# A change to a kernel

A Trainium2 kernel in raw Bass. Each change is traced through the code before it is run; then its result is given, and at the end why.

## The inputs

From the reference program:

~~~python
kernel_name = 'mk_conv_preact_d4_conv_nhwc64_r2_b68665'
~~~

The reference program's inputs, by name, type and shape:

~~~text
x: float32 [1, 256, 256, 32]
L0_conv_src_mask: int32 [1, 256]
L0_conv_norm_scale: float32 [32]
L0_conv_norm_bias: float32 [32]
L0_conv_Wl: float32 [32, 64]
L0_conv_bl: float32 [64]
L0_conv_Wr: float32 [32, 64]
L0_conv_br: float32 [64]
L0_conv_Wlg: float32 [32, 64]
L0_conv_blg: float32 [64]
L0_conv_Wrg: float32 [32, 64]
L0_conv_brg: float32 [64]
L0_conv_Wog: float32 [32, 64]
L0_conv_bog: float32 [64]
L0_conv_out_norm_scale: float32 [64]
L0_conv_out_norm_bias: float32 [64]
L0_conv_Wo: float32 [64, 32]
L0_conv_bo: float32 [32]
L1_conv_src_mask: int32 [1, 256]
L1_conv_norm_scale: float32 [32]
L1_conv_norm_bias: float32 [32]
L1_conv_Wl: float32 [32, 64]
L1_conv_bl: float32 [64]
L1_conv_Wr: float32 [32, 64]
L1_conv_br: float32 [64]
L1_conv_Wlg: float32 [32, 64]
L1_conv_blg: float32 [64]
L1_conv_Wrg: float32 [32, 64]
L1_conv_brg: float32 [64]
L1_conv_Wog: float32 [32, 64]
L1_conv_bog: float32 [64]
L1_conv_out_norm_scale: float32 [64]
L1_conv_out_norm_bias: float32 [64]
L1_conv_Wo: float32 [64, 32]
L1_conv_bo: float32 [32]
L2_conv_src_mask: int32 [1, 256]
L2_conv_norm_scale: float32 [32]
L2_conv_norm_bias: float32 [32]
L2_conv_Wl: float32 [32, 64]
L2_conv_bl: float32 [64]
L2_conv_Wr: float32 [32, 64]
L2_conv_br: float32 [64]
L2_conv_Wlg: float32 [32, 64]
L2_conv_blg: float32 [64]
L2_conv_Wrg: float32 [32, 64]
L2_conv_brg: float32 [64]
L2_conv_Wog: float32 [32, 64]
L2_conv_bog: float32 [64]
L2_conv_out_norm_scale: float32 [64]
L2_conv_out_norm_bias: float32 [64]
L2_conv_Wo: float32 [64, 32]
L2_conv_bo: float32 [32]
L3_conv_W_in: float32 [32, 128]
L3_conv_conv_w: float32 [64, 4]
L3_conv_conv_b: float32 [64]
L3_conv_W_x: float32 [64, 34]
L3_conv_W_dt: float32 [2, 64]
L3_conv_b_dt: float32 [64]
L3_conv_A_log: float32 [64, 16]
L3_conv_D_skip: float32 [64]
L3_conv_W_out: float32 [64, 32]
~~~

## The kernel

This version passes the check below. Parts that the changes do not touch are left out, as marked.

~~~python
from contextlib import ExitStack
import concourse.bass as bass
from concourse import mybir
P = 128
F32 = mybir.dt.float32
BF16 = mybir.dt.bfloat16
I32 = mybir.dt.int32
ALU = mybir.AluOpType
ACT = mybir.ActivationFunctionType
def mamba_layer(nc, shared, dt_dram, out):
    T, N = out.shape[2], out.shape[1]
    DM = 32
    D = 64
# ... lines 14 to 19 left out
    W = 2 * HALF
    DG = 8
# ... lines 22 to 25 left out
    with ExitStack() as ctx:
# ... lines 27 to 55 left out
        hs = sb("hs", [P, H_RING, W])
# ... lines 57 to 60 left out
        py = [ps(f"py{q}", [P, HALF]) for q in range(2)]
# ... lines 62 to 175 left out
        def half(q):
            return slice(q * HALF, (q + 1) * HALF)
        with nc.Block() as block:
            @block.tensor
            def _(pe):
                def pre(k, par, op):
# ... lines 182 to 200 left out
                    else:
# ... lines 202 to 204 left out
                        for n in range(2):
                            rows = slice(D * n, D * n + D)
                            nc.tensor.matmul(misc[n][:, :], w_bc[rows, b, :], act[par][rows, half(q)],
                                             start=True, stop=True).then_inc(misc_ready[n], 1)
                def sum_states(k, par, s):
                    g = S * k + s
                    q, dg = divmod(s, DG)
                    if dg == 0:
# ... lines 213 to 217 left out
                        nc.tensor.matmul(py[q][:, :], w_skip[:, :], act[par][:, half(q)], start=True, stop=False,
                                         skip_group_check=True)
# ... lines 220 to 224 left out
                def steps(k, par, s, first, last):
# ... lines 226 to 235 left out
                    for n in range(2):
                        rows = slice(D * n, D * n + D)
# ... lines 238 to 252 left out
            def _(a):
                a.preload_act_table_set("natural_log_exp_and_others")
                a.wait_ge(shared.x_in, shared.X_LOADS)
                def pre(k, par, op):
                    if op in ("xg0", "xg1"):
                        q = int(op[2])
                        rows = slice(2 * DM * q, 2 * DM * q + 2 * DM)
# ... lines 260 to 342 left out
                def steps(k, par, s, first, last):
# ... lines 344 to 356 left out
            def _(v):
                def gate(k, par, q):
# ... lines 359 to 369 left out
                def steps(k, par, s, first, last):
# ... lines 371 to 383 left out
                def post(k, par, op):
                    if op == "gate1":
                        gate(k, par, 1)
                    else:
# ... lines 388 to 390 left out
                        nc.vector.tensor_tensor(fin[:, :].rearrange("p (n t) -> p n t", n=SUB),
                                                py[1][:, :].rearrange("p (n t) -> p n t", n=SUB),
                                                xm[:, :, bass.ds(SUB * k, SUB)].rearrange("p t n -> p n t"),
                                                ALU.add).then_inc(fin_done, 1)
                schedule(v, "vector", pre, steps, post)
            @block.gpsimd
            def _(g_):
                def steps(k, par, s, first, last):
                    g = S * k + s
                    q, dg = divmod(s, DG)
                    if dg == 0:
                        g_.wait_ge(misc_used[0], use(k, f"cq{q}") + 1)
                        g_.wait_ge(misc_used[1], use(k, f"cq{q}") + 1)
                    g_.wait_ge(h_ready, g + 1)
                    nc.gpsimd.tensor_tensor(hs[:, s % H_RING, :], hs[:, s % H_RING, :], cs[q][:, :],
                                            ALU.mult).then_inc(hc_ready, 1)
                def pre(k, par, op):
# ... lines 408 to 410 left out
                    if op[:-1] == "loss":
                        g_.wait_ge(sp_act_done, k + 1)
                        nc.gpsimd.tensor_tensor(sp_v[:, cols], sp_v[:, cols], sp_u[:, cols], ALU.subtract).then_inc(sp_loss, 1)
                    elif op[:-1] == "log":
                        g_.wait_ge(sp_loss, i)
                        nc.gpsimd.tensor_tensor(dt[:, cols], dt[:, cols], sp_v[:, cols], ALU.subtract).then_inc(sp_log, 1)
                    elif op[:-1] == "dt":
                        g_.wait_ge(sp_log, i)
                        g_.wait_ge(sp_relu, k + 1)
                        nc.gpsimd.tensor_tensor(dt[:, cols], dt[:, cols], sp_x[:, cols], ALU.add).then_inc(dt_ready, 1)
                    else:
                        g_.wait_ge(dt_ready, i)
                        nc.gpsimd.tensor_tensor(dtx[par][:, cols], dt[:, cols], act[par][:, cols], ALU.mult).then_inc(dtx_ready, 1)
                schedule(g_, "gpsimd", pre, steps, lambda *_: None)
            @block.sync
            def _(sp):
                def steps(k, par, s, first, last):
# ... lines 428 to 433 left out
                    rows = dt_dram[par, q, DG * dg:DG * dg + DG, :, :].rearrange("d n c -> d (n c)")
# ... lines 435 to 440 left out
C = 32
HID = 64
BAND = 4
TAPS_B = 2 * BAND + 1
UNIT = 512
HALFROWS = 32
UNITS = 16
LAYERS = 3
TRI_W = ("w_r", "w_rg", "w_l", "w_lg", "w_og")
DIAG = HALFROWS * TAPS_B
# ... lines 451 to 454 left out
def triangle_layers(nc, w, scratch, x3, shared):
    left_dram, corner_dram, r_dram, v_dram = scratch
    T_RING, G_RING, SQ_RING, W_RING = 6, 4, 4, 3
    with ExitStack() as ctx:
# ... lines 459 to 468 left out
        gate = sb("gate", [P, G_RING, UNIT])
        sq = sb("sq", [P, SQ_RING, UNIT])
# ... lines 471 to 476 left out
        var1, var3 = sb("var1", [P, 2, 32]), sb("var3", [P, 4, 32])
        sel1, sel3 = sb("sel1", [P, 2, P]), sb("sel3", [P, 4, P])
        mats = {n: sb(n, [P, P]) for n in TRI_W}
        w_r, w_rg, w_l, w_lg, w_og = (mats[n] for n in TRI_W)
        w_o, w_ob = (sb(n, [P, 2 * C]) for n in ("w_o", "w_ob"))
        vec32, vec64, small = sb("vec32", [P, 3]), sb("vec64", [P, 7]), sb("small", [P, 14])
# ... lines 483 to 486 left out
        bank = [ctx.enter_context(nc.psum_tensor(f"t_bank{i}", [P, UNIT], F32)) for i in range(8)]
        flat = rwin[:, :, :].rearrange("p s k -> p (s k)")
        xd, sd, sl = (flat[:, 2 * DIAG * i:2 * DIAG * (i + 1)].rearrange("p (w d) -> p w d", w=2) for i in range(3))
        left = flat[:, 6 * DIAG:10 * DIAG].rearrange("p (q d) -> p q d", q=4)
# ... lines 491 to 495 left out
        def x_unit(n):
            o = BAND + n * UNIT
            return xc[:, o:o + UNIT]
        def xn_unit(n):
            return xn[:, n * UNIT:(n + 1) * UNIT]
        def first_row(n, g):
            return P * (n // UNITS) + HALFROWS * g + 2 * (n % UNITS)
        def pair(t, p):
            return t[2 * C * p:2 * C * p + 2 * C]
        A3 = list(range(2 * UNITS))
        BLOCKS1 = [list(range(8 * b, 8 * b + 8)) for b in range(4)]
        BLOCKS3 = [list(range(a, b)) for a, b in ((0, 8), (8, 14), (14, 22), (22, 28), (28, 32))]
        A3_STEP = [44 + n if n < 14 else 46 + n for n in A3]
# ... lines 509 to 522 stand in the diff
                steps[s]["left"].append(part)
            for k in range(3):
                steps[14 + k]["lt"].append(k)
            at = 0
# ... lines 527 to 537 stand in the diff
            for t, s in enumerate(where):
                steps[s]["band"].append(t)
            while not any(steps[-1].values()):
                steps.pop()
            return steps
        STEPS = plan()
        tile_step = {t: s for s, st in enumerate(STEPS) for t in st["band"]}
# ... lines 545 to 551 stand in the diff
            filled = [0] * 8
            use, at = {}, {}
            tiles, gates, squares, blocks = 0, 0, 0, 0
            release = {}
            last_tile, last_gate = {}, {}
# ... lines 557 to 559 left out
            def fill(b, key):
                filled[b] += 1
                use[key] = filled[b]
# ... lines 563 to 570 left out
            def take_gate(key):
# ... lines 572 to 574 left out
                at[key] = slot
                release[key] = last_gate.get(slot)
                last_gate[slot] = key
            def take_square(key):
                nonlocal squares
                at[key] = squares
                squares += 1
            for l in range(LAYERS):
                for b, what in ((0, "mean"), (1, "dev"), (3, "bias"), (2, "shift")):
# ... lines 584 to 592 stand in the diff
                        for i in range(2):
                            if part == 0:
                                fill(2 + i, (l, "ldiag", i))
                            elif part == 1:
                                fill(4 + i, (l, "lvar", i))
                            elif part < 4:
                                fill(2 + i, (l, "lval", part - 2, i))
                                fill(4 + i, (l, "lgate", part - 2, i))
                    for k in st["lt"]:
                        fill(1, (l, "lt", k))
                    for n in st["a3"]:
                        for p in range(2):
# ... lines 605 to 610 stand in the diff
                        for p in range(2):
                            fill(4 + p, (l, "gate", n, p))
                            take_gate((l, "sig", n, p))
                    for n in st["val1"]:
                        for p in range(2):
                            fill(2 + p, (l, "val", n, p))
                            stores[take_tile((l, "r", n, p))] += 32
                            use[l, "stored", n, p] = stores[at[l, "r", n, p]]
                        use[l, "stores", n] = tuple(stores)
                    for n in st["v1"]:
                        take_square((l, "sq1", n))
                    for n in st["v3"]:
                        for p in range(2):
# ... lines 624 to 632 stand in the diff
                    for b in st["root3"]:
                        blocks += 1
                        use[l, "root3", b] = (blocks, at[l, "sq3", BLOCKS3[b][-1], 1] + 1)
                for n in A3:
                    for p in range(2):
                        key = (l, "v", n, p)
                        loads[take_tile(key)] += 32
                        use[l, "loaded", n, p] = loads[at[key]]
                for q in range(TILES // 2):
                    slot = chunks % W_RING
                    chunks += 1
                    at[l, "chunk", q] = slot
# ... lines 645 to 650 left out
        use, at, release = numbering()
        last_chunk = TILES // 2 - 1
        full = [sem(f"full{i}") for i in range(8)]
        free = [sem(f"free{i}") for i in range(8)]
# ... lines 655 to 673 left out
        def tile_free(eng, key):
# ... lines 675 to 677 left out
            l, kind, n, p = before
            if kind == "r":
                eng.wait_ge(tile_stored[at[before]], use[l, "stored", n, p])
            else:
                eng.wait_ge(full[2], use[l, "y1", n])
        with nc.Block() as block:
            @block.sync
            def _(sp):
# ... lines 686 to 719 left out
                def store_window(l, q):
                    slot = at[l, "chunk", q]
                    t = 2 * q + 1
                    for tt in (t - 1, t):
                        sp.wait_ge(free[band_bank(tt)], use[l, "band", tt])
# ... lines 725 to 735 left out
                def store_x(n):
                    sp.wait_ge(x_done, 2 * UNITS * (LAYERS - 1) + n + 1)
                    for g in range(4):
                        row = first_row(n, g)
                        sp.dma_start(x3[:, row:row + 2, :].rearrange("c r k -> c (r k)"),
                                     x_unit(n)[C * g:C * g + C, :]).then_inc(x_stored[n // UNITS], 16)
# ... lines 742 to 745 left out
                def store_left(l, q):
                    if q == 0:
                        sp.wait_ge(free[1], use[l, "lt", 2])
# ... lines 749 to 764 left out
                def load_left(l, first):
                    if first == 0:
                        sp.wait_ge(l_stored, 16 * L_STORES * (l + 1))
                    for w_ in range(2):
                        for t in range(first, first + 3):
                            count = len(range(t, P, TAPS_B))
                            o = ((w_ * WIN_B + t) * 2 * TAPS_B + (TAPS_B - t) % TAPS_B) * HID
                            sp.dma_start(lc[t:P:TAPS_B, w_, :, :].rearrange("p d h -> p (d h)"),
                                         bass.AP(left_dram.tensor, left_dram.offset + o,
                                                 [[2 * TAPS_B * TAPS_B * HID, count], [1, TAPS_B * HID]])).then_inc(lc_loaded, 16)
                for l in range(LAYERS):
                    if l > 0:
                        sp.wait_ge(full[3], use[l - 1, "y2", 2 * UNITS - 1])
                        sp.wait_ge(free[3], use[l - 1, "y2", 2 * UNITS - 1])
                    for dst, name in layer_loads:
                        sp.dma_start(dst[tuple(slice(None) for _ in dst.shape)], w[f"l{l}_{name}"]).then_inc(w_loaded, 16)
                    for s, st in enumerate(STEPS):
# ... lines 782 to 794 left out
                        if l == LAYERS - 1:
                            if s == 60:
                                t = TILES - 1
                                sp.wait_ge(full[band_bank(t)], use[l, "band", t])
                                for dst, name in shared.weights:
                                    sp.dma_start(dst[tuple(slice(None) for _ in dst.shape)], w[name]).then_inc(shared.w_in, 16)
                            for n in st["bc3"]:
                                store_x(n)
                                if n == 15:
                                    sp.wait_ge(x_stored[0], 16 * 4 * UNITS)
# ... lines 805 to 810 left out
                sp.wait_ge(x_stored[1], 16 * 4 * UNITS)
# ... lines 812 to 815 left out
            def _(pe):
                def wait_bank(b, key):
                    if use[key] > 1:
                        pe.wait_ge(free[b], use[key] - 1)
# ... lines 820 to 859 left out
                def turn_left(l, k):
                    if k == 0:
                        pe.wait_ge(l_masked, 3 * l + 3)
                    wait_bank(1, (l, "lt", k))
# ... lines 864 to 869 left out
                def rstd_rows(l, kind, n):
                    b, i = (in_block1 if kind == "root1" else in_block3)[n]
                    pe.wait_ge(rstd_done, use[l, kind, b][0])
                    return rstd[:, use[l, kind, b][0] % 2, :], i
                def band(l, t):
# ... lines 875 to 880 left out
                    wait_bank(b, (l, "band", t))
                    for e in range(2):
                        h = 2 * j + e
                        m = nc.tensor.matmul(bank[b][:, e * COLS:(e + 1) * COLS], lwin[:, slot, LROW * h + BAND:LROW * h + BAND + P],
                                             rwin[:, slot, h * COLS:(h + 1) * COLS], start=(e == 0), stop=True, skip_group_check=True)
                    m.then_inc(full[b], 1)
                def project(l, kind, n, mat, first):
                    for p in range(2):
                        wait_bank(first + p, (l, kind, n, p))
                    for g in range(4):
                        hs = g % 2 ^ n % 2
                        m = nc.tensor.matmul(bank[first + g // 2][HID * hs:HID * hs + HID, :],
                                             mat[C * g:C * g + C, HID * (g % 2):HID * (g % 2) + HID],
# ... lines 894 to 899 stand in the diff
                pe.wait_ge(consts, 16 * len(const_loads))
                for l in range(LAYERS):
                    prepare(l)
                    pe.wait_ge(w_scaled, l + 1)
                    for st in STEPS:
# ... lines 905 to 919 stand in the diff
                        for part in st["left"]:
# ... lines 921 to 946 stand in the diff
                        for n in st["v1"]:
                            b, i = in_block1[n]
# ... lines 949 to 980 stand in the diff
                    a.dma_start(dst[tuple(slice(None) for _ in dst.shape)], w[name]).then_inc(consts, 16)
                LOGS, SIGS = "natural_log_exp_and_others", "sigmoid_and_others"
                loaded_set = [None]
                def tables(name):
# ... lines 985 to 987 left out
                def norm_root(l):
                    tables(LOGS)
                    a.wait_ge(full[1], use[l, "dev"])
                    if l == 0:
                        a.wait_ge(zeroed, 2)
                    nc.scalar.activation(gn_scale[:, :], bank[1][:, 0:1], ACT.Ln, bias=eps[:, 0:1]).then_inc(free[1], 1)
                    a.wait_ge(free[1], use[l, "dev"])
                    nc.scalar.activation(gn_scale[:, :], gn_scale[:, :], ACT.Exp, scale=-0.5).then_inc(gn_rs, 1)
                last_bc = {}
                for l in range(LAYERS):
                    for kind, bc, blocks in (("root1", "bc1", BLOCKS1), ("root3", "bc3", BLOCKS3)):
                        for b, blk in enumerate(blocks):
                            last_bc[use[l, kind, b][0]] = use[l, bc, blk[-1]]
                def root(l, kind, b, rows):
                    k, squares = use[l, kind, b]
                    tables(LOGS)
                    a.wait_ge(var_done, squares)
                    if k > 2:
                        a.wait_ge(full[7], last_bc[k - 2])
                    nc.scalar.activation(rstd[0:rows, k % 2, :], bank[6][0:rows, :], ACT.Ln, bias=eps[0:rows, 1:2]).then_inc(log_done, 1)
                    a.wait_ge(log_done, k)
                    nc.scalar.activation(rstd[0:rows, k % 2, :], rstd[0:rows, k % 2, :], ACT.Exp, scale=-0.5).then_inc(rstd_done, 1)
                def left_side(l, part):
                    for w_ in range(2) if part == 0 else ():
                        a.wait_ge(full[2 + w_], use[l, "ldiag", w_])
                        nc.scalar.activation(xd[:, w_, :], bank[2 + w_][:, 0:DIAG], ACT.Identity, bias=norm_b[:, 0:1])
# ... lines 1014 to 1027 left out
                def gate_free(key):
# ... lines 1029 to 1031 left out
                    l, kind, n, p = before
                    if kind == "sig":
                        a.wait_ge(free[2 + p], use[l, "val", n, p])
                    else:
                        a.wait_ge(full[3], use[l, "y2", n])
                for l in range(LAYERS):
                    norm_root(l)
                    a.wait_ge(bias_done, l + 1)
                    for st in STEPS:
# ... lines 1041 to 1044 left out
                        for n in st["a1"]:
                            a.wait_ge(full[0], use[l, "c1", n])
                            if l > 0:
                                a.wait_ge(x_done, 2 * UNITS * (l - 1) + n + 1)
                            nc.scalar.activation(xn_unit(n), bank[0][:, :], ACT.Identity, bias=norm_b[:, 0:1]).then_inc(free[0], 1)
                        for part in st["left"]:
                            left_side(l, part)
                        for k in st["lt"]:
                            d0, d1 = 4 * k, min(4 * k + 4, TAPS_B)
                            a.wait_ge(full[1], use[l, "lt", k])
                            nc.scalar.copy(left_t[:, :, d0:d1, :].rearrange("p f d h -> p d f h"),
                                           bank[1][:, 0:P * (d1 - d0)].rearrange("p (d f h) -> p d f h", f=2, h=HID)
                                           ).then_inc(free[1], 1)
                        for n in st["a3"]:
                            tables(SIGS)
                            for p in range(2):
                                q = at[l, "sq3", n, p]
# ... lines 1062 to 1067 stand in the diff
                                nc.scalar.activation(gate[:, at[key], :], bank[4 + p][:, :], ACT.Sigmoid, bias=bias[:, 4:5]).then_inc(free[4 + p], 1)
                        for n in st["gate1"]:
                            tables(SIGS)
                            for p in range(2):
                                key = (l, "sig", n, p)
# ... lines 1073 to 1079 stand in the diff
            def _(v):
                nc.vector.memset(zeros, 0.0).then_inc(zeroed, 1)
                nc.vector.memset(xc[:, 0:BAND], 0.0)
                nc.vector.memset(xc[:, BAND + 2 * HALFROWS * COLS:], 0.0)
                nc.vector.memset(eps[:, 0:1], 1e-5)
                nc.vector.memset(eps[:, 1:2], 1e-6).then_inc(zeroed, 1)
                for part in range(4):
                    v.wait_ge(x_loaded[part], 64)
                    for n in range(8 * part, 8 * part + 8):
                        m = nc.vector.bn_stats(stats[:, n, :], x_unit(n))
                m.then_inc(gn_mid, 1)
                def prepare(l):
# ... lines 1092 to 1098 left out
                    nc.vector.scalar_tensor_tensor(group_dev[:, 1:2], group_dev[:, 0:1], group_dev[:, 0:1],
                                                   mean_var[:, 1:2], ALU.mult, ALU.add).then_inc(stat_done, 1)
                    v.wait_ge(consts, 16 * len(const_loads))
                    v.wait_ge(gn_rs, l + 1)
                    nc.vector.tensor_scalar(norm_w[:, :], center32[:, :], gn_scale[:, 0:1], None, ALU.mult).then_inc(gn_out, 1)
                    v.wait_ge(w_loaded, ALL_W * (l + 1))
                    v.wait_ge(full[3], use[l, "bias"])
                    nc.vector.tensor_tensor(bias[:, :], bank[3][:, 0:5], vec64[:, 0:5], ALU.add).then_inc(free[3], 1)
                    v.wait_ge(full[2], use[l, "shift"])
                    nc.vector.tensor_scalar(norm_b[:, :], bank[2][:, 0:1], -1.0, None, ALU.mult).then_inc(free[2], 1)
# ... lines 1109 to 1114 left out
                    nc.vector.tensor_scalar(w_ob[:, :], w_o[:, :], vec64[:, 6:7], None, ALU.mult).then_inc(mask_done, 1)
                    v.wait_ge(mask_done, l + 1)
                    nc.vector.tensor_scalar(w_o[:, :], w_o[:, :], vec64[:, 5:6], None, ALU.mult).then_inc(w_scaled, 1)
                def left_side(l, part):
                    for w_ in range(2) if part == 1 else ():
                        v.wait_ge(lroot_done, 2 * l + w_ + 1)
                        nc.vector.tensor_tensor(xd[:, w_, :], xd[:, w_, :], sd[:, w_, :], ALU.mult).then_inc(lnorm_done, 1)
                    for p in range(2) if part in (2, 3) else ():
# ... lines 1123 to 1125 left out
                        nc.vector.scalar_tensor_tensor(left[:, 2 * p + w_, :], bank[2 + p][:, 0:DIAG], bias[:, 0:1], sl[:, p, :],
                                                       ALU.add, ALU.mult).then_inc(free[2 + p], 1)
# ... lines 1128 to 1132 left out
                    for again in range(2):
                        nc.vector.tensor_tensor(l4, l4, mask_rows[:, :, BAND:BAND + HALFROWS].unsqueeze(3).to_broadcast(
                            [P, 4, HALFROWS, TAPS_B]), ALU.mult).then_inc(l_masked, 1)
# ... lines 1136 to 1138 left out
                    nc.vector.tensor_tensor(l4, l4, mi, ALU.mult).then_inc(l_masked, 1)
                def band(l, t):
                    q, j = divmod(t, 2)
                    b, slot = band_bank(t), at[l, "chunk", q]
                    v.wait_ge(full[b], use[l, "band", t])
                    if j == 0 and use[l, "out", q] > 16 * chunk_dmas(q):
                        v.wait_ge(win_stored[slot], use[l, "out", q] - 16 * chunk_dmas(q))
                    nc.vector.tensor_tensor(vwin[:, slot, UNIT * j:UNIT * j + UNIT].rearrange("p (h k) -> p h k", k=COLS),
                                            bank[b][:, :].rearrange("p (h k) -> p h k", k=COLS),
                                            mask_k[:, :].unsqueeze(1).to_broadcast([P, 2, COLS]), ALU.mult).then_inc(free[b], 1)
                for l in range(LAYERS):
# ... lines 1150 to 1164 stand in the diff
                            for p in range(2):
                                slot = at[l, "v", n, p]
                                v.wait_ge(sq3_done, 4 * UNITS * l + 2 * n + p + 1)
                                v.wait_ge(free[4 + p], use[l, "og", n, p])
                                nc.vector.tensor_tensor(tile[:, slot, :], bank[p][:, :], gate[:, at[l, "open", n, p], :],
                                                        ALU.mult).then_inc(free[p], 1)
                        for n in st["val1"]:
                            for p in range(2):
                                key = (l, "r", n, p)
                                v.wait_ge(free[4 + p], use[l, "gate", n, p])
                                v.wait_ge(full[2 + p], use[l, "val", n, p])
                                tile_free(v, key)
                                nc.vector.scalar_tensor_tensor(tile[:, at[key], :], bank[2 + p][:, :], bias[:, 1:2],
# ... lines 1178 to 1187 stand in the diff
                            if n == 2 * UNITS - 1:
                                m.then_inc(gn_mid, 1)
            @block.gpsimd
            def _(g_):
                def right_stored(l, n):
                    for slot in range(T_RING):
                        if use[l, "stores", n][slot]:
                            g_.wait_ge(tile_stored[slot], use[l, "stores", n][slot])
                def load_window(l, q):
                    slot = at[l, "chunk", q]
# ... lines 1198 to 1201 left out
                    if q >= W_RING:
                        t = 2 * (q - W_RING) + 1
                        g_.wait_ge(full[band_bank(t)], use[l, "band", t])
# ... lines 1205 to 1219 left out
                def build_left(l, q):
                    slot = at[l, "chunk", q]
                    w_, hc = divmod(q, 16)
                    if q == 0:
                        g_.wait_ge(lc_loaded, 16 * LC_LOADS * (l + 1))
                        g_.wait_ge(consts, 16 * len(const_loads))
                    if q >= W_RING:
                        t = 2 * (q - W_RING) + 1
                        g_.wait_ge(full[band_bank(t)], use[l, "band", t])
                    nc.gpsimd.tensor_tensor(lwin[:, slot, :].rearrange("p (h m c) -> p h m c", h=HC, c=TAPS_B),
                                            band_mask[:, :].rearrange("p (m c) -> p m c", c=TAPS_B).unsqueeze(1).to_broadcast(
                                                [P, HC, 15, TAPS_B]),
                                            lc[:, w_, :, HC * hc:HC * hc + HC].rearrange("p c h -> p h c").unsqueeze(2).to_broadcast(
                                                [P, HC, 15, TAPS_B]), ALU.mult).then_inc(l_built, 1)
                for l in range(LAYERS):
                    for s, st in enumerate(STEPS):
                        for n in st["a1"]:
                            q = at[l, "sq1", n]
                            g_.wait_ge(free[0], use[l, "c1", n])
                            if q >= SQ_RING:
# ... lines 1240 to 1246 stand in the diff
                                load_window(l, t // 2)
                                if t < 64:
                                    build_left(l, t // 2)
def _layout(f):
# ... lines 1251 to 1267 left out
    var1, var3, sel1, sel3 = zeros(P, 2, 32), zeros(P, 4, 32), zeros(P, 2, P), zeros(P, 4, P)
    for g in range(4):
        p, half = divmod(g, 2)
        for v in range(2):
            var1[32 * g:32 * g + 32, v, 4 * v + g] = 1 / 32
# ... lines 1273 to 1279 stand in the diff
        o = f"l{layer}_"
        for dst, name in (("w_r", "Wr"), ("w_rg", "Wrg"), ("w_l", "Wl"), ("w_lg", "Wlg"), ("w_og", "Wog")):
            a[o + dst] = np.tile(two_blocks(k(name)), (2, 1))
        a[o + "w_o"] = two_blocks(k("Wo"))
        a[o + "vec32"] = np.tile(np.stack([k("norm_scale"), k("norm_bias"), k("bo")], 1), (4, 1))
# ... lines 1285 to 1289 left out
        rows = np.stack([np.stack([padded[128 * w_ + 64 * p + 32 * half:][:HALFROWS + 2 * BAND]
# ... lines 1291 to 1330 left out
        self.weights, at = [], 0
# ... lines 1332 to 1345 left out
def kernel(**inputs):
# ... lines 1347 to 1359 left out
    dt_dram = nc.dram_tensor("dt_rows", (2, 2, 64, 2, 512), F32, kind="Internal").ap()
# ... lines 1361 to 1363 left out
~~~

## The check

Each version is built for the chip and then run in the instruction-level simulator with its race detector on. The run must end, and the outputs must be finite and agree with the reference within bounds. A version can fail by a data race, a semaphore race, a deadlock, NaN or inf, wrong values, a read of memory that it has not written, or a refusal by the build. The simulator fills memory that was never written with NaN and refuses most reads of bytes that still belong to an earlier tile. The race detector takes semaphore waits and drains, with what follows from them, as order. Queue order serves between TensorE's matmuls and transposes, except in the row-tile case below; on another engine it does not order a compute instruction's write after an earlier compute instruction's read, whatever the distance. It also counts as data races, when nothing orders them, two engines on one PSUM bank and 32-partition quadrant, reads included; two matmuls from different row tiles of one tiling mode into one bank and quadrant; and two Pool instructions in which different Q7 cores both read or both write the same 16 partitions, the cores being counted from each operand's start partition. A wait on an engine's compute instruction covers its earlier compute instructions. Most reads of SBUF or PSUM bytes last written under another tensor's name are refused, padding included.

## Change 1, to the kernel above

~~~diff
--- before.py
+++ after.py
@@ -509,14 +509,18 @@
         in_block1 = {n: (b, i) for b, blk in enumerate(BLOCKS1) for i, n in enumerate(blk)}
         in_block3 = {n: (b, i) for b, blk in enumerate(BLOCKS3) for i, n in enumerate(blk)}
         TILES = 68
-        KINDS = ("lt", "bc1", "bc3", "a1", "left", "a3", "gate1", "val1", "v1", "v3", "root1", "root3", "band")
+        KINDS = ("lt", "bc1", "bc3", "a1", "left", "a3", "gate1", "val1", "v1", "v3", "y1", "y2", "root1", "root3", "band")
         def plan():
             steps = [{k: [] for k in KINDS} for _ in range(90)]
             for n in A3:
-                for kind, lag in (("a1", 0), ("v1", 1), ("bc1", 10), ("gate1", 11), ("val1", 12)):
+                for kind, lag in (("a1", 0), ("gate1", 11), ("val1", 12)):
                     steps[n + lag][kind].append(n)
+                steps[n // 2 * 2 + 10]["bc1"].append(n)
+                steps[n // 4 * 4 + 4]["v1"].append(n)
                 steps[A3_STEP[n]]["a3"].append(n)
-                steps[A3_STEP[n] + 1]["v3"].append(n)
+                steps[A3_STEP[n // 2 * 2 + 1] + 1]["v3"].append(n)
+                steps[A3_STEP[n] + 1]["y1"].append(n)
+                steps[A3_STEP[n + 1] + 1 if n + 1 in A3 else A3_STEP[n] + 2]["y2"].append(n)
             for b, blk in enumerate(BLOCKS1):
                 steps[blk[-1] + 2]["root1"].append(b)
             for part, s in enumerate((1, 2, 10, 11, 12)):
@@ -527,11 +531,10 @@
             for b, blk in enumerate(BLOCKS3):
                 root = A3_STEP[blk[-1]] + 2
                 steps[root]["root3"].append(b)
-                at = max(at, root + 1)
-                for n in blk:
-                    steps[at]["bc3"].append(n)
-                    if at < 78 or len(steps[at]["bc3"]) == 2:
-                        at += 1
+                at = max(at, root)
+                for n in blk[::2]:
+                    steps[at]["bc3"] += [n, n + 1]
+                    at += 2 if at < 78 else 1
             per_step = [2] * 4 + [3] * 8
             where = [s for k, s in zip(per_step, range(29, 41)) for _ in range(k)]
             where += [45 + t // 3 for t in range(32)] + [56, 56, 57, 57]
@@ -545,7 +548,11 @@
         def band_bank(t):
             st = STEPS[tile_step[t]]
             j = st["band"].index(t)
-            return (1, 7, 1)[j] if tile_step[t] < A3_STEP[0] else (7, 2, 3)[j]
+            return (1, 7, 0)[j] if tile_step[t] < A3_STEP[0] else (7, 2, 3)[j]
+        def bc1_bank(n):
+            return (7, 1 if n < 22 else 0)[n % 2]
+        def bc3_bank(n):
+            return (7, 3)[n % 2]
         def chunk_dmas(q):
             return 1 if q < 32 else 8
         def numbering():
@@ -584,9 +591,7 @@
                     fill(b, (l, what))
                 for st in STEPS:
                     for n in st["bc1"]:
-                        fill(7, (l, "bc1", n))
-                    for n in st["bc3"]:
-                        fill(7, (l, "bc3", n))
+                        fill(bc1_bank(n), (l, "bc1", n))
                     for n in st["a1"]:
                         fill(0, (l, "c1", n))
                     for part in st["left"]:
@@ -605,6 +610,10 @@
                             fill(p, (l, "c3", n, p))
                             fill(4 + p, (l, "og", n, p))
                             take_gate((l, "open", n, p))
+                    for n in st["y1"]:
+                        fill(2, (l, "y1", n))
+                    for n in st["y2"]:
+                        fill(3, (l, "y2", n))
                     for t in st["band"][:1 if st["val1"] else 2]:
                         fill(band_bank(t), (l, "band", t))
                     for n in st["gate1"]:
@@ -624,9 +633,8 @@
                             take_square((l, "sq3", n, p))
                     for t in st["band"][1 if st["val1"] else 2:]:
                         fill(band_bank(t), (l, "band", t))
-                    for n in st["v3"]:
-                        fill(2, (l, "y1", n))
-                        fill(3, (l, "y2", n))
+                    for n in st["bc3"]:
+                        fill(bc3_bank(n), (l, "bc3", n))
                     for b in st["root1"]:
                         blocks += 1
                         use[l, "root1", b] = (blocks, at[l, "sq1", BLOCKS1[b][-1]] + 1)
@@ -894,6 +902,13 @@
                                              xn_unit(n)[C * g:C * g + C, :], start=True, stop=True, skip_group_check=True)
                         if g % 2 == 1:
                             m.then_inc(full[first + g // 2], 1)
+                def output(b, n, mat, halves):
+                    for p in range(2):
+                        for hs in range(2):
+                            g = 2 * p + (hs ^ n % 2)
+                            m = nc.tensor.matmul(bank[b][C * g:C * g + C, :], mat[HID * hs:HID * hs + HID, C * hs:C * hs + C],
+                                                 halves[p][HID * hs:HID * hs + HID, :], start=True, stop=True, skip_group_check=True)
+                    return m
                 def first_square(l, kind, b):
                     if use[l, kind, b][0] > 1:
                         pe.wait_ge(log_done, use[l, kind, b][0] - 1)
@@ -905,15 +920,10 @@
                         for n in st["bc1"]:
                             rows, i = rstd_rows(l, "root1", n)
                             cg = 32 * (i % 4)
-                            wait_bank(7, (l, "bc1", n))
-                            nc.tensor.matmul(bank[7][:, :], sel1[cg:cg + 32, i // 4, :], rows[cg:cg + 32, :],
-                                             start=True, stop=True).then_inc(full[7], 1)
-                        for n in st["bc3"]:
-                            rows, i = rstd_rows(l, "root3", n)
-                            cg = 64 * (i % 2)
-                            wait_bank(7, (l, "bc3", n))
-                            nc.tensor.matmul(bank[7][:, :], sel3[cg:cg + 64, i // 2, :], rows[cg:cg + 64, :],
-                                             start=True, stop=True).then_inc(full[7], 1)
+                            b = bc1_bank(n)
+                            wait_bank(b, (l, "bc1", n))
+                            nc.tensor.matmul(bank[b][:, :], sel1[cg:cg + 32, i // 4, :], rows[cg:cg + 32, :],
+                                             start=True, stop=True).then_inc(full[b], 1)
                         for n in st["a1"]:
                             wait_bank(0, (l, "c1", n))
                             nc.tensor.matmul(bank[0][:, :], norm_w[:, :], x_unit(n), start=True, stop=True).then_inc(full[0], 1)
@@ -921,26 +931,43 @@
                             left_side(l, part)
                         for k in st["lt"]:
                             turn_left(l, k)
+                        for n in st["v3"]:
+                            b, i = in_block3[n]
+                            if i == 0:
+                                first_square(l, "root3", b)
+                            if n % 2 == 0:
+                                pe.wait_ge(sq3_done, 4 * UNITS * l + 2 * n + 4)
+                            for p in range(2):
+                                cg = 64 * (i % 2) + 32 * p
+                                nc.tensor.matmul(bank[6][cg:cg + 32, :], var3[:, i // 2, :], sq[:, at[l, "sq3", n, p] % SQ_RING, :],
+                                                 start=(i < 2), stop=True, skip_group_check=True).then_inc(var_done, 1)
                         for n in st["a3"]:
+                            project(l, "og", n, w_og, 4)
                             for p in range(2):
                                 wait_bank(p, (l, "c3", n, p))
                             for p in range(2):
                                 slot = at[l, "v", n, p]
                                 pe.wait_ge(tile_loaded[slot], use[l, "loaded", n, p])
                                 for hs in range(2):
-                                    o = HID * (hs ^ p)
+                                    o = HID * (hs ^ p ^ n % 2)
                                     m = nc.tensor.matmul(bank[p][o:o + HID, :], center64[HID * hs:HID * hs + HID, HID * hs:HID * hs + HID],
                                                          tile[HID * hs:HID * hs + HID, slot, :], start=True, stop=True, skip_group_check=True)
                                 m.then_inc(full[p], 1)
+                        for n in st["y1"]:
+                            wait_bank(2, (l, "y1", n))
                             for p in range(2):
-                                wait_bank(4 + p, (l, "og", n, p))
-                            for p in range(2):
-                                nc.tensor.matmul(bank[4 + p][:, :], pair(w_og, p), pair(xn_unit(n), p), start=True, stop=True).then_inc(full[4 + p], 1)
+                                pe.wait_ge(free[p], use[l, "c3", n, p])
+                        for n in st["y2"]:
+                            wait_bank(3, (l, "y2", n))
+                        for n in st["y1"]:
+                            output(2, n, w_o, [tile[:, at[l, "v", n, p], :] for p in range(2)]).then_inc(full[2], 1)
+                        for n in st["y2"]:
+                            output(3, n, w_ob, [gate[:, at[l, "open", n, p], :] for p in range(2)]).then_inc(full[3], 1)
                         split = 1 if st["val1"] else 2
                         for t in st["band"][:split]:
                             band(l, t)
                         for n in st["gate1"]:
-                            pe.wait_ge(free[7], use[l, "bc1", n])
+                            pe.wait_ge(free[bc1_bank(n)], use[l, "bc1", n])
                             project(l, "gate", n, w_rg, 4)
                         for n in st["val1"]:
                             project(l, "val", n, w_r, 2)
@@ -949,32 +976,19 @@
                             cg = 32 * (i % 4)
                             if i == 0:
                                 first_square(l, "root1", b)
-                            pe.wait_ge(sq1_done, 2 * UNITS * l + n + 1)
+                            if n % 4 == 0:
+                                pe.wait_ge(sq1_done, 2 * UNITS * l + n + 4)
                             nc.tensor.matmul(bank[6][cg:cg + 32, :], var1[:, i // 4, :], sq[:, at[l, "sq1", n] % SQ_RING, :],
                                              start=(i < 4), stop=True, skip_group_check=True).then_inc(var_done, 1)
-                        for n in st["v3"]:
-                            b, i = in_block3[n]
-                            if i == 0:
-                                first_square(l, "root3", b)
-                            for p in range(2):
-                                cg = 64 * (i % 2) + 32 * p
-                                pe.wait_ge(sq3_done, 4 * UNITS * l + 2 * n + p + 1)
-                                nc.tensor.matmul(bank[6][cg:cg + 32, :], var3[:, i // 2, :], sq[:, at[l, "sq3", n, p] % SQ_RING, :],
-                                                 start=(i < 2), stop=True, skip_group_check=True).then_inc(var_done, 1)
                         for t in st["band"][split:]:
                             band(l, t)
-                        for n in st["v3"]:
-                            wait_bank(2, (l, "y1", n))
-                            for p in range(2):
-                                pe.wait_ge(free[p], use[l, "c3", n, p])
-                                m = nc.tensor.matmul(bank[2][HID * p:HID * p + HID, :], w_o[:, :], tile[:, at[l, "v", n, p], :],
-                                                     start=True, stop=True, skip_group_check=True)
-                            m.then_inc(full[2], 1)
-                            wait_bank(3, (l, "y2", n))
-                            for p in range(2):
-                                m = nc.tensor.matmul(bank[3][HID * p:HID * p + HID, :], w_ob[:, :], gate[:, at[l, "open", n, p], :],
-                                                     start=True, stop=True, skip_group_check=True)
-                            m.then_inc(full[3], 1)
+                        for n in st["bc3"]:
+                            rows, i = rstd_rows(l, "root3", n)
+                            cg = 64 * (i % 2)
+                            b = bc3_bank(n)
+                            wait_bank(b, (l, "bc3", n))
+                            nc.tensor.matmul(bank[b][:, :], sel3[cg:cg + 64, i // 2, :], rows[cg:cg + 64, :],
+                                             start=True, stop=True).then_inc(full[b], 1)
             @block.scalar
             def _(a):
                 for dst, name in const_loads:
@@ -1062,6 +1076,7 @@
                                 a.wait_ge(full[p], use[l, "c3", n, p])
                                 a.wait_ge(var_done, q - SQ_RING + 1)
                                 nc.scalar.activation(sq[:, q % SQ_RING, :], bank[p][:, :], ACT.Square).then_inc(sq3_done, 1)
+                            for p in range(2):
                                 key = (l, "open", n, p)
                                 a.wait_ge(full[4 + p], use[l, "og", n, p])
                                 gate_free(key)
@@ -1073,7 +1088,7 @@
                                 a.wait_ge(full[4 + p], use[l, "gate", n, p])
                                 gate_free(key)
                                 nc.scalar.activation(gate[:, at[key], :], bank[4 + p][:, :], ACT.Sigmoid, bias=bias[:, 3:4]).then_inc(free[4 + p], 1)
-                        for n in st["v3"]:
+                        for n in st["y1"]:
                             a.wait_ge(full[2], use[l, "y1", n])
                             nc.scalar.copy(xn_unit(n), bank[2][:, :]).then_inc(free[2], 1)
             @block.vector
@@ -1150,15 +1165,16 @@
                     prepare(l)
                     for s, st in enumerate(STEPS):
                         for n in st["bc1"]:
-                            v.wait_ge(full[7], use[l, "bc1", n])
-                            nc.vector.tensor_tensor(xn_unit(n), xn_unit(n), bank[7][:, :], ALU.mult).then_inc(free[7], 1)
-                        for n in st["bc3"]:
-                            v.wait_ge(full[7], use[l, "bc3", n])
-                            v.wait_ge(free[2], use[l, "y1", n])
-                            nc.vector.tensor_tensor(xn_unit(n), xn_unit(n), bank[7][:, :], ALU.mult).then_inc(free[7], 1)
+                            b = bc1_bank(n)
+                            v.wait_ge(full[b], use[l, "bc1", n])
+                            nc.vector.tensor_tensor(xn_unit(n), xn_unit(n), bank[b][:, :], ALU.mult).then_inc(free[b], 1)
                         for part in st["left"]:
                             left_side(l, part)
-                        split = 1 if st["val1"] else 2
+                        for n in st["y2"]:
+                            v.wait_ge(full[3], use[l, "y2", n])
+                            nc.vector.scalar_tensor_tensor(x_unit(n), bank[3][:, :], vec32[:, 2:3], x_unit(n),
+                                                           ALU.add, ALU.add).then_inc(free[3], 1)
+                        split = 1
                         for t in st["band"][:split]:
                             band(l, t)
                         for n in st["a3"]:
@@ -1178,10 +1194,11 @@
                                                                gate[:, at[l, "sig", n, p], :], ALU.add, ALU.mult).then_inc(free[2 + p], 1)
                         for t in st["band"][split:]:
                             band(l, t)
-                        for n in st["v3"]:
-                            v.wait_ge(full[3], use[l, "y2", n])
-                            nc.vector.scalar_tensor_tensor(x_unit(n), bank[3][:, :], vec32[:, 2:3], x_unit(n),
-                                                           ALU.add, ALU.add).then_inc(free[3], 1)
+                        for n in st["bc3"]:
+                            b = bc3_bank(n)
+                            v.wait_ge(full[b], use[l, "bc3", n])
+                            v.wait_ge(free[2], use[l, "y1", n])
+                            nc.vector.tensor_tensor(xn_unit(n), xn_unit(n), bank[b][:, :], ALU.mult).then_inc(free[b], 1)
                         for n in (STEPS[s - 1]["bc3"] if s else []) + (st["bc3"] if s == len(STEPS) - 1 else []):
                             v.wait_ge(x_done, 2 * UNITS * l + n + 1)
                             m = nc.vector.bn_stats(stats[:, n, :], x_unit(n))
@@ -1240,7 +1257,7 @@
                                 g_.wait_ge(var_done, q - SQ_RING + 1)
                             nc.gpsimd.tensor_tensor(sq[:, q % SQ_RING, :], xn_unit(n), xn_unit(n), ALU.mult).then_inc(sq1_done, 1)
                         for n in st["bc3"]:
-                            g_.wait_ge(free[7], use[l, "bc3", n])
+                            g_.wait_ge(free[bc3_bank(n)], use[l, "bc3", n])
                             nc.gpsimd.tensor_tensor(x_unit(n), x_unit(n), xn_unit(n), ALU.add).then_inc(x_done, 1)
                         for t in STEPS[s + 2]["band"] if s + 2 < len(STEPS) else ():
                             if t % 2 == 0:
@@ -1273,7 +1290,8 @@
             sel1[4 * v + g::32, v, 32 * g:32 * g + 32] = 1
         for v in range(4):
             var3[64 * half:64 * half + 64, v, 4 * v + half] = 1 / 64
-            sel3[32 * p + 4 * v + half::64, v, 32 * g:32 * g + 32] = 1
+            for odd in range(2):
+                sel3[64 * odd + 32 * p + 4 * v + (half ^ odd), v, 32 * g:32 * g + 32] = 1
     a["var1"], a["var3"], a["sel1"], a["sel3"] = var1, var3, sel1, sel3
     for layer in range(3):
         k = lambda n: f[f"L{layer}_conv_{n}"]
~~~

### Trace

1. Hunks in order.
 - KINDS gains y1, y2. `plan` pairs bc1, groups v1 by four, pairs v3, splits y1/y2 from v3, and places bc3 in pairs from the root's own step.
 - `band_bank` third early entry 1→0; new `bc1_bank` (7 and 1/0) and `bc3_bank` (7 and 3).
 - `numbering`: bc1 fills `bc1_bank`; y1/y2 move before the bands; bc3 moves after them.
 - PE: new `output` into banks 2/3; bc1, bc3, v1, v3, y1, y2 reordered; c3 offset gains `n % 2`; og goes through `project`.
 - ScalarE: a3 split into two p-loops; the bank 2 copy is keyed by y1.
 - VectorE: bc1/bc3 use the new banks; y2 moves early; split is 1; bc3 moves late.
 - Pool: waits on `free[bc3_bank(n)]`.
 - `sel3` rows swap by parity for the upper 64.
 No hunk touches `last_bc` or `root`.

2. Plan by hand. A3_STEP is 44..57 for n<14, then 60..77. BLOCKS3 roots are at 53, 59, 69, 75, 79. bc3 pairs: 0→53, 2→55, 4→57, 6→59 (at=61); 8→61, 10→63, 12→65 (at=67); block 2 starts at max(67,69)=69 with n=14. y1 is at 45..58, then 61..78. y2 of n is one a3 step later: n=0→46, n=12→58, n=13→61.

3. Does v1 in groups of four stall the SQ ring? Pool's square for n=4 waits `var_done` ≥ 1. On PE in step 4, c1 of unit 4 precedes v1 of units 0..3, and those wait `sq1_done` ≥ 4, which steps 0..3 deliver. No cycle. For v3, units 0,1 come at step 46 before a3 of unit 2, whose Square waits `var_done`; PE issues v3 first. This also closes.

4. Does `output` put two row tiles in one bank and quadrant? `g = 2 * p + (hs ^ n % 2)`: each g occurs once, so each 32-partition quadrant gets one matmul from one 64-row tile. The Trainium skill's PSUM page names different row tiles in one bank and quadrant as the collision; quadrants here are disjoint, and `wait_bank` separates successive fills. c3 likewise sends each hs to its own 64 partitions.

5. Gate ring: the open gates of unit n reuse those of n-2, and `gate_free` waits `full[3]` for y2 of n-2, issued in a3's step of n. PE reaches it without needing ScalarE's sigmoid of that step: y1 of n-1 waits `free[p]` from the previous step. No cycle there.

6. bc1 and bc3 now alternate banks, so who else uses their counts? `root` says `a.wait_ge(full[7], last_bc[k - 2])`, and `last_bc[use[l, kind, b][0]] = use[l, bc, blk[-1]]`. The last units of BLOCKS1 are 7, 15, 23, 31 and of BLOCKS3 are 7, 13, 21, 27, 31, all odd. Their `use` is now the fill number of bank 1, 0 or 3, while the wait is still on bank 7. Two questions: does a low value lose the order on `rstd`, and can a high value never be reached?

7. Low value: root k also waits `var_done` ≥ its squares. The block's last v1/v3 follows, on PE, the last bc of block k-2 (k=3: v1 of 23 at step 24, bc1 of 7 at 16; k=9: v3 of 31 at 78, bc3 of 21 at 75). The TensorE page says matmuls complete in program order, so the reads of `rstd` are covered. No race follows.

8. High value, layer 0, early roots. Bank 7 fills: even bc1 (steps 10,12,..40).
 - k=3, step 25: bank 1 has dev, bc1 of 1,3,5, lt 0, lt 1, then bc1 of 7, number 7. Bank 7 has 8 by step 24. Met.
 - k=4, step 33: bc1 of 15 is bank 1 number 12. Bank 7 has 10 by step 28, a band at 29, bc1 of 20 at 30: 12. Met.

9. k=5, step 53: bc1 of 23 is in bank 0: mean, 32 c1, itself = 34. Bank 7: 16 even bc1 plus 12 bands (j=1, steps 29..40) = 28, then one j=0 band per step from 45: 34 at step 50. Met.
 k=6, step 59: bc1 of 31 is bank 0: mean 1, c1 32, bc1 of 23,25,27,29,31 = 5, bands at steps 33..39 = 7, total 45. Bank 7: 28, bands at 45..57 = 13, bc3 of 0,2,4 = 3, total 44; bc3 of 6 at step 59 makes 45. PE needs only root 5 for it, and steps 58 and 59 have no a3. Met, with nothing to spare.

10. k=7, step 69: `last_bc[5]` is `use[0, "bc3", 7]`, bank 3. Its fills: bias 1; ldiag 1; lval 2; val1 of 32 units = 32, making 36. Bands with j=2 at steps 45..54 = 10. y2 of units 0..12 = 13. bc3 of 1, 3, 5, 7 = 4. The number is 63.
 Bank 7 before that root: 45 at step 59, then bc3 of 8, 10, 12 at steps 61, 63, 65: 48. All bands ended at step 57. The next fill is bc3 of 14 at step 69, where `rstd_rows` executes `pe.wait_ge(rstd_done, use[l, kind, b][0])`, that is 7.

11. Can anything else raise `full[7]` from 48 to 63? Every bank 7 fill is bc1, bc3 or a band; layer 1's lie behind step 69 on PE. ScalarE sits at root 7 with `full[7]` at most 48, and PE at latest waits for `rstd_done` 7, which ScalarE's Exp gives only after that wait. The root's place inside ScalarE's step is in left-out lines, but no place changes the circle. It holds on every schedule.

12. Remaining places, briefly. Pool's `free[bc3_bank(n)]` matches VectorE's increment. PE's gate wait uses `free[bc1_bank(n)]`, matching too. `sel3` and the parity flips are value matters that come after the stop.

13. The ranking is short. The certain fault is the stale `full[7]` wait against bank 3's number 63, in layer 0 at root step 69. The races examined close through `var_done`, `wait_bank` and disjoint quadrants. The forecast is a hang: ScalarE and PE waiting on each other, with the other engines behind them.

Verdict before the run: it deadlocks (chance of passing: 3 in 100).

### Result

The version deadlocked.

~~~text
DeadlockException: Deadlock detected!
simulate(): machine quiescent with 20 timeline(s) still parked — deadlock:
  core 0 I-11246: parked on SemWait { wait: SyncWait { sync_type: semaphore, id: 154, ant_name: Some("t_sq3_done"), wait_mode: sem_ge_imm, wait_value: Some(47), wait_reg: None }, receive_overhead_ns: 11 }
  core 0 I-13608: parked on SemWait { wait: SyncWait { sync_type: semaphore, id: 117, ant_name: Some("t_free7"), wait_mode: sem_ge_imm, wait_value: Some(49), wait_reg: None }, receive_overhead_ns: 35 }
  core 0 I-3653: parked on SemWait { wait: SyncWait { sync_type: semaphore, id: 157, ant_name: Some("t_rstd_done"), wait_mode: sem_ge_imm, wait_value: Some(7), wait_reg: None }, receive_overhead_ns: 12 }
[cut]
~~~

## Trying a fix

Steps 6, 10 and 11 already found this fault. PE's wait for `t_rstd_done` 7 belongs to `rstd_rows` for unit 14, `t_free7` 49 to Pool for that unit's bank 7 fill, and `t_sq3_done` 47 to VectorE in unit 23's step, 69. ScalarE's line is not among those printed before the cut.

~~~diff
--- before.py
+++ after.py
@@ -1010,7 +1010,7 @@
                 last_bc = {}
                 for l in range(LAYERS):
-                    for kind, bc, blocks in (("root1", "bc1", BLOCKS1), ("root3", "bc3", BLOCKS3)):
+                    for kind, bc, blocks, bank_of in (("root1", "bc1", BLOCKS1, bc1_bank), ("root3", "bc3", BLOCKS3, bc3_bank)):
                         for b, blk in enumerate(blocks):
-                            last_bc[use[l, kind, b][0]] = use[l, bc, blk[-1]]
+                            last_bc[use[l, kind, b][0]] = (bank_of(blk[-1]), use[l, bc, blk[-1]])
                 def root(l, kind, b, rows):
                     k, squares = use[l, kind, b]
@@ -1018,5 +1018,6 @@
                     a.wait_ge(var_done, squares)
                     if k > 2:
-                        a.wait_ge(full[7], last_bc[k - 2])
+                        last_bank, last_use = last_bc[k - 2]
+                        a.wait_ge(full[last_bank], last_use)
                     nc.scalar.activation(rstd[0:rows, k % 2, :], bank[6][0:rows, :], ACT.Ln, bias=eps[0:rows, 1:2]).then_inc(log_done, 1)
                     a.wait_ge(log_done, k)
~~~

The wait now names the bank whose fill it counts. Root 7 needs bank 3 fill 63, unit 7's bc3 from step 59, and every other root likewise waits for a bc matmul of an earlier step. PE's order covers the block's even units in bank 7. No memory or count is added. The risk is what the hang hid: the parity flips in `sel3` and `output`, the layer boundary, and left-out waits. The values agree on paper, so a pass is likely. Chance of passing: 82 in 100.

The patched version passed the check.

The pass confirms that the waits in `root` caused the hang and that no second fault showed; the patched version was not run on a chip. The patch cures the fault, adds no wait, and keeps the spread over banks. No other printed wait mixes bank and count. The forecast's "every other root likewise waits for a bc matmul" is too wide: `if k > 2:` exempts roots 1 and 2.

## Why change 1 failed

A fill number means something only on the semaphore of the bank it was counted for. The rule comes from the code's own numbering: `fill(b, key)` stores `filled[b]`. Before the change every bc1 and bc3 filled bank 7, so `full[7]` and the stored count belonged together. A chip would hang too (not run): the Trainium skill's page on hangs names unsatisfiable semaphore waits.

The trace in hindsight. The forecast was right, by the real cause. Step 6 found the mismatch of bank and count, and steps 10 and 11 decided it; these hold.

Step 5 is too wide at two places. The open gates of units 0 and 1 have no unit n-2 in the layer, and y2 of unit 12 is issued at step 58, two steps before a3 of unit 14. The second only makes that wait easier to meet, and neither bears on the hang. Step 5 also leaned on `take_gate` and `gate_free`, partly left out; step 11 said openly that the root's place in ScalarE's step is unseen. VectorE's parked wait for 47, the count of unit 23's first square, shows that not even this square had come, which fits a root ahead of it. Step 12 left `sel3` and the parity flips unchecked; the patched version keeps them and passes, which settles them for the simulator only.

To carry over. When a change spreads one operation's output over several banks whose semaphores count fills, find every wait that uses its fill number, also in untouched lines, and check that semaphore and count come from the same bank, up to the last root.
